# A change to a kernel

A Trainium2 kernel in raw Bass. Each change is traced through the code before it is run; then its result is given, and at the end why.

## The inputs

From the reference program:

~~~python
kernel_name = 'mk_gnn_resnorm_d1_gnn_r8_6ab0a4'
_drawn_inputs = setup_inputs
def setup_inputs(seed: int=0):
    np.random.seed(seed)
    _w = jnp.asarray
    def _rec_inputs():
        import jax
        import jax.numpy as jnp
        _gk = jax.random.key(seed)
        x = -0.0005121 + 1.001 * jax.random.normal(jax.random.fold_in(_gk, 1), (6250, 64), jnp.float32)
        src = jax.random.randint(jax.random.fold_in(_gk, 2), (200000,), 0, 6250, jnp.int32)
        dst = jax.random.randint(jax.random.fold_in(_gk, 3), (200000,), 0, 6250, jnp.int32)
        _o = jnp.argsort(dst, stable=True)
        src = src[_o]
        dst = dst[_o]
        return (x, src, dst)
    x, src, dst = _rec_inputs()
    def _L0_gnn_setup():
        import jax, jax.numpy as jnp
        import numpy as np
        N_NODES = 6250
        N_EDGES = 100000
        IN_CH = 64
        HID = 128
        OUT_CH = 64
        BN_EPS = 1e-05
        key = jax.random.key(seed)
        k = jax.random.split(key, 6)
        x = jax.random.normal(k[0], (N_NODES, IN_CH), dtype=jnp.float32)
        edge_index = jax.random.randint(k[1], (2, N_EDGES), 0, N_NODES, dtype=jnp.int64)
        gamma = jnp.ones((IN_CH,), dtype=jnp.float32)
        beta = jnp.zeros((IN_CH,), dtype=jnp.float32)
        W1 = jax.random.normal(k[2], (2 * IN_CH, HID), dtype=jnp.float32) * 0.05
        b1 = jnp.zeros((HID,), dtype=jnp.float32)
        W2 = jax.random.normal(k[3], (HID, OUT_CH), dtype=jnp.float32) * 0.05
        b2 = jnp.zeros((OUT_CH,), dtype=jnp.float32)
        return {'x': x, 'edge_index': edge_index, 'gamma': gamma, 'beta': beta, 'W1': W1, 'b1': b1, 'W2': W2, 'b2': b2}
    _L0_gnn_all = _L0_gnn_setup()
    _L0_gnn_in = {k: v for k, v in _L0_gnn_all.items() if k in ('gamma', 'beta', 'W1', 'b1', 'W2', 'b2')}
    del _L0_gnn_all
    return {'x': x, 'src': src, 'dst': dst, 'L0_gnn_gamma': _L0_gnn_in['gamma'], 'L0_gnn_beta': _L0_gnn_in['beta'], 'L0_gnn_W1': _L0_gnn_in['W1'], 'L0_gnn_b1': _L0_gnn_in['b1'], 'L0_gnn_W2': _L0_gnn_in['W2'], 'L0_gnn_b2': _L0_gnn_in['b2']}
def setup_inputs(seed=0):
    import zlib
    import numpy as np
    out = dict(_drawn_inputs(seed))
    spreads = {'L0_gnn_gamma': (1.0, 0.2),
     'L0_gnn_beta': (0.0, 0.504),
     'L0_gnn_b1': (0.0, 0.1),
     'L0_gnn_b2': (0.0, 0.1)}
    factors = {}
    for name, (base, spread) in spreads.items():
        noise = np.random.default_rng([zlib.crc32(name.encode()), seed]).standard_normal(out[name].shape)
        drawn = base * np.exp(spread * noise) if base else spread * noise
        out[name] = jnp.asarray(drawn.astype(out[name].dtype))
    for name, factor in factors.items():
        out[name] = (out[name] * factor).astype(out[name].dtype)
    return out
~~~

## The kernel

This version passes the check below. Parts that the changes do not touch are left out, as marked.

~~~python
import concourse.bass as bass
import concourse.mybir as mybir
import numpy as np
from contextlib import ExitStack
def edge_conv_program(nc, x, src, dst, gamma, beta, W1, b1, W2, b2, out):
    f32, i32, bf16 = mybir.dt.float32, mybir.dt.int32, mybir.dt.bfloat16
    ALU, ACT, AX = mybir.AluOpType, mybir.ActivationFunctionType, mybir.AxisListType
    P = 128
    N, C = x.shape
    E = src.shape[0]
    HID = W1.shape[1]
    C1 = C + 1
    TG = 4
    GE = TG * P
    WI = 2
    WE = WI * GE
    SL = 42
    NPC = 3
    SR = SL * NPC
    WB = 7
    NI = -(-E // (2 * WE)) * WI
    NW = -(-(NI // WI) // WB) * WB
    NI = NW * WI
    S = NW * WE
    BASE = (0, E - S)
    TILES = S // P
    SB = 112
    NB = TILES // SB
    PN, TN = P, -(-N // P)
    LR = N - (PN - 1) * TN
    XG = -(-TN // TG)
    TH = -(-TN // 2)
    AG = -(-TH // TG)
    AU = 2 * AG - (TN % 2 if TH % TG == 1 else 0)
    AS = 4
    NOH = 14
    AHEAD = 5
    PICKED = 29
    REST = 8
    NX = 12
    NXB = 8
    LEAD = (10.5, 5.0)
    NS = 4
    LB = NW - WB
    GROUPS = [(w, w + WB) for w in range(0, LB, WB)] + [(LB, NW - 2), (NW - 2, NW - 1), (NW - 1, NW)]
    ROWS = 64 + SL
    SCALE = -(2.0 ** 112)
    EPS = 1e-5
    FAR = 1.0e6
    GT = -(-E // P)
    ND = 6
    assert C == 64 and HID == P and S <= E < 2 * S and TILES == NB * SB and 0 < LR < TN and PN * TN <= N + SL and TN == 2 * TH - 1 and NW <= P
    assert E - S >= 1 and 2 * S - E >= GE and SB % TG == 0
    total = PICKED * TN
# ... lines 55 to 64 left out
    LAST = NI - 3
    LATE = NI - 6
# ... lines 67 to 69 left out
    def wide_rows(k):
        return k in gathered and gathered.index(k) >= NX
    def wide_slot(i):
        return (i + NX // 2) % NXB
    taken = [k for k in range(NI) if not wide_rows(k)]
    def progress(m):
        last = 8 * (len(gathered) - NX)
        step = gathered[NX] + (NI - gathered[NX]) * m / last
        return divmod(int(4 * (step - LEAD[0] + (LEAD[0] - LEAD[1]) * m / last)), 4)
    def sides(k):
        return 1 if k == 0 else 2
    def landed(g):
        return 16 * TG * sides(gathered[g])
    def wide_landed(i):
        return 16 * TG * 2 * (i // NXB + 1)
    HT = TG // 2
    HE = GE // 2
    keys_dram = nc.dram_tensor("keys_dram", [NW, 2 * WE], bf16, kind="Internal").ap()
    reset_dram = nc.dram_tensor("reset_dram", [NW, 2 * WE], bf16, kind="Internal").ap()
    a_dram = nc.dram_tensor("a_dram", [N + SL, NPC, HID], bf16, kind="Internal").ap()
    b_dram = nc.dram_tensor("b_dram", [P * TN, HID], f32, kind="Internal").ap()
    xp_dram = nc.dram_tensor("xp_dram", [N + SL, C], f32, kind="Internal").ap()
    ctx = ExitStack()
    with ctx:
        def sb(name, shape, dt=f32):
            return ctx.enter_context(nc.sbuf_tensor(name, shape, dt))
        def pb(name, shape, dt=f32):
            return ctx.enter_context(nc.psum_tensor(name, shape, dt))
        def sem(name):
            return ctx.enter_context(nc.semaphore(name))
# ... lines 100 to 104 left out
        slot0 = sb("slot0", [P, 1])
        slot_row = sb("slot_row", [P, SL])
        slot_rep = sb("slot_rep", [1, SR])
        slot_key = sb("slot_key", [P, 1])
# ... lines 109 to 116 left out
        order_col = sb("order_col", [NW, 1])
        last_key = sb("last_key", [P, NI, TG, 2])
        first_a = sb("first_a", [1, 2, NW + 1], i32)
        first_o = sb("first_o", [1, 2, NW + 1], i32)
# ... lines 121 to 172 left out
        onehot = best[0:SR, 3 * GE:5 * GE].bitcast(bf16).rearrange("p (u h e) -> p u h e", u=2, h=2)
        pick = best[:, 5 * GE:5 * GE + 2 * TG * 2 * SL].rearrange("p (u n s) -> p u n s", u=2, s=SL)
        a_st = oh[:, :, :].rearrange("p n e -> p (n e)")[:, 0:2 * AS * TG * NPC * HID]\
            .rearrange("p (s t h w c) -> p s t h w c", s=AS, t=TG, h=2, w=NPC)
# ... lines 177 to 201 left out
        ps_acc = pb("ps_acc", [P, GE])
# ... lines 203 to 205 left out
        acc_v = ps_acc[0:ROWS, 0:WB * C1].rearrange("p (w c) -> p w c", c=C1)
        slots_ps = ps_acc[:, GE - SL:GE]
        slots_v = slots_ps.rearrange("p (a n) -> p a n", a=1).to_broadcast([P, TG * 2, SL])
        ps_xt = [ps_x, ps_k]
        ps_a = [ps_x, ps_mr, ps_k, ps_t]
# ... lines 211 to 219 left out
        X_PARTS = [(0, 3 * TG), (3 * TG, TH)]
        SRC_GROUPS = [(1, 3), (3, 5), (5, NB)]
        LAST_GROUPS = [(i, h) for i in range(WI) for h in range(2)]
# ... lines 223 to 252 left out
        oh_ready, segment_ps = sem("oh_ready"), sem("segment_ps")
        distance, onehot_ready, pick_ready = sem("distance"), sem("onehot_ready"), sem("pick_ready")
        x_ps, x_sb = sem("x_ps"), sem("x_sb")
        hid_ps, hid_sb = sem("hid_ps"), sem("hid_sb")
        msg_ps, turn_ps, run_ready = sem("msg_ps"), sem("turn_ps"), sem("run_ready")
        rows_sb = sem("rows_sb")
        acc_ps, added = sem("acc_ps"), sem("added")
# ... lines 260 to 266 left out
        def overlapped(ap, start, rows_, width, stride):
            return bass.AP(tensor=ap.tensor, offset=start, ap=[[stride, rows_], [1, width]])
        def unit_tiles(u):
            return min(TG, (TN + 1 - u % 2) // 2 - u // 2 * TG)
        def node_blocks(eng, body):
            with eng.Fori(0, N // P) as b:
                body(b, b * P)
            if N % P:
                body(N // P, N - P)
        def edge_tiles(eng, body):
            with eng.Fori(0, E // P) as i:
                body(i, i * P)
            if E % P:
                body(E // P, E - P)
        @block.sync
        def _(sp):
# ... lines 283 to 304 left out
            def load_src(m):
                if m > 0:
                    sp.wait_ge(node_key_ready, m)
                for h in range(2):
                    e0 = BASE[h] + picked[m] * GE
                    sp.dma_start(src_b[:, h * GE:(h + 1) * GE],
                                 src[e0:e0 + GE].rearrange("(a e) -> a e", a=1).to_broadcast([PN, GE])).then_inc(src_b_in, 16)
            sp.wait_ge(keys_ready, 2)
            sp.dma_start(keys_dram, keys[:, :, :].rearrange("w h e -> w (h e)")).then_inc(keys_out, 16)
            sp.wait_ge(reset_ready, 1)
            sp.dma_start(reset_dram, reset[:, :, :].rearrange("w h e -> w (h e)")).then_inc(keys_out, 16)
            sp.wait_ge(zeros_ready, 2)
            sp.dma_start(a_dram[PN * TN:N + SL, :, :].rearrange("n w c -> n (w c)"), zeros[0:N + SL - PN * TN, :]).then_inc(keys_out, 16)
            sp.dma_start(xp_dram[N:N + SL, :], zeros_f[0:SL, :]).then_inc(xp_out, 16)
            sp.wait_ge(src_f_ready, 2)
            load_src(0)
            def load_keys(w):
                s = w % NS
                sp.dma_start(kb[0:SR, s, :], keys_dram[w:w + 1, :].to_broadcast([SR, 2 * WE])).then_inc(key_in[s], 16)
            def load_resets(w):
                s = w % NS
                pair = bass.AP(tensor=reset_dram.tensor, offset=w * 2 * WE, ap=[[WE, 2], [0, C], [1, WE]])
                sp.dma_start(rb[:, s, :], pair).then_inc(rst_in[s], 16)
# ... lines 328 to 350 left out
            def starts(ap, last):
                _, firsts = nc.values_load_multi_w_load_instructions(
                    ap, engines=[mybir.EngineType.SP], min_val=0, max_val=last,
                    skip_runtime_bounds_check_because="in_order is set only where every start lies in 0..last")
                return firsts
            def load_table(w):
                s = w % NS
                firsts = starts(first_a[0:1, :, w], N)
                for h in range(2):
                    sp.dma_start(aw[:, s, h, :], a_dram[bass.ds(firsts[h], SL), :, :].rearrange("n w c -> (n w) c")).then_inc(aw_in[s], 16)
            def load_window(w):
                load_keys(w)
                load_table(w)
                load_resets(w)
            def load_nodes(b):
                if b > 0:
                    sp.wait_ge(xwin_used, b)
                for h in range(2):
                    firsts = starts(first_o[0:1, h, b * WB:(b + 1) * WB], N)
                    for p in range(WB):
                        sp.dma_start(xwin[h * 64:h * 64 + SL, p, :], xp_dram[bass.ds(firsts[p], SL), :]).then_inc(xwin_in, 16)
            def store_nodes(b):
                sp.wait_ge(y_ready, b + 1)
                for w in range(b * WB, (b + 1) * WB):
                    if w > 0:
                        sp.wait_ge(y_out, 32 * w)
                    firsts = starts(first_o[0:1, :, w], N - SL)
                    for h in range(2):
                        sp.dma_start(out[bass.ds(firsts[h], SL), :], y[h * 64:h * 64 + SL, w % WB, :]).then_inc(y_out, 16)
            with sp.If(windowed == 1):
                sp.wait_ge(weights_ready, 2)
# ... lines 382 to 415 left out
                def node_block(b, first):
                    sp.wait_ge(g_step, b * 6 + 2)
                    sp.dma_start(xblk[:, :], x[bass.ds(first, P), :]).then_inc(g_x_in, 16)
                    sp.wait_ge(g_y, b + 1)
                    sp.dma_start(out[bass.ds(first, P), :], yblk[:, :]).then_inc(g_out, 16)
# ... lines 421 to 423 left out
        def _(pool):
            pool.memset(ident[:, :], 0.0).then_inc(consts_ready, 1)
            pool.wait_ge(consts_ready, 1)
            pool.affine_select(out=ident[:, :], in_=ident[:, :], compare_op=ALU.not_equal, fill=1.0, base=0,
                               pattern=[[-1, P]], channel_multiplier=1).then_inc(consts_ready, 1)
            pool.iota(slot_row[:, :], pattern=[[1, SL]], base=1, channel_multiplier=0,
                      allow_small_or_imprecise_dtypes=True).then_inc(consts_ready, 1)
            pool.iota(slot_rep[:, :], pattern=[[1, SL], [0, NPC]], base=1, channel_multiplier=0,
                      allow_small_or_imprecise_dtypes=True).then_inc(consts_ready, 1)
            pool.iota(part_col[:, :], pattern=[[0, 1]], base=0, channel_multiplier=1,
# ... lines 434 to 437 left out
            def gather(g):
                k = gathered[g]
                b, q = divmod(k * TG, SB)
                for t in range(TG):
                    if (g, t) in tables_at:
                        pool.wait_ge(*tables_at[g, t])
                    for h in range(sides(k)):
                        pool.indirect_dma_start(xs[:, g, t, h, :], None, x[:, :],
                                                bass.IndirectOffsetOnAxis(ap=src_ix[:, b, q + t, h:h + 1], axis=0))\
                            .then_inc(rows_in[g], 16)
            def gather_wide(i):
# ... lines 449 to 453 left out
                if i >= NXB:
                    pool.wait_ge(wide_ps, i - NXB + 1)
                elif i >= NXB - NX // 2:
                    pool.wait_ge(x_ps, 2 * u + 2)
                b, q = divmod(k * TG, SB)
# ... lines 459 to 482 left out
                def scatter(p):
                    pool.indirect_dma_start(out[:, :], bass.IndirectOffsetOnAxis(ap=tail_ix[0:ROWS, p:p + 1], axis=0),
                                            y[:, p, :], None, bounds_check=nodes, oob_is_err=False).then_inc(tail_out, 16)
# ... lines 486 to 496 left out
                def edge_tile(i, first):
                    loaded = pool.to_reg(i * 48 + 48)
                    pool.wait_ge(src_ix_ready, 2)
                    pool.wait_ge(g_in, loaded)
                    for side in range(2):
                        pool.indirect_dma_start(pair[:, side, :], None, x[:, :],
                                                bass.IndirectOffsetOnAxis(ap=pair_ix[:, side:side + 1], axis=0)).then_inc(g_pair_in, 16)
                edge_tiles(pool, edge_tile)
        @block.scalar
        def _(act):
# ... lines 507 to 517 left out
            act.dma_start(b1c[:, :], b1.rearrange("(c a) -> c a", a=1)).then_inc(par_in, 16)
            act.dma_start(b2b[:, :], b2.rearrange("(a c) -> a c", a=1).to_broadcast([P, C])).then_inc(par_in, 16)
            act.sem_inc(g_out, 16)
            act.sem_inc(g_acc_sb, 1)
# ... lines 522 to 532 left out
            def x_hi_piece(g):
                t0, t1 = g * TG, min(TN, g * TG + TG)
                act.activation(xtab[0:PN, t0:t1, 0, :], xn[0:PN, t0:t1, :], ACT.Copy).then_inc(x_hi, 1)
# ... lines 536 to 540 left out
            def split_hi(u):
                n = unit_tiles(u)
                act.wait_ge(a_ps, u // 2 + 1)
                if u >= 2 * AS and u % 2 == 0:
                    act.wait_ge(a_out[u // 2 % AS], 32 * (u // (2 * AS)))
                act.activation(a_st[0:PN, u // 2 % AS, 0:n, u % 2, 0, :],
                               ps_a[u % 4][0:PN, 0:n * HID].rearrange("p (t c) -> p t c", c=HID), ACT.Copy).then_inc(a_hi, 1)
            def split_mid(u):
                n = unit_tiles(u)
                act.wait_ge(a_rest, u + 1)
                act.activation(a_st[0:PN, u // 2 % AS, 0:n, u % 2, 1, :],
                               ps_a[u % 4][0:PN, 0:n * HID].rearrange("p (t c) -> p t c", c=HID), ACT.Copy).then_inc(a_mid, 1)
# ... lines 553 to 559 left out
            for g in range(AG):
# ... lines 561 to 566 left out
                act.activation(b_st[g][0:PN, 0:n, 0, :], ps_a[2 * (AG + g) % 4][0:PN, 0:n * HID].rearrange("p (t c) -> p t c", c=HID),
                               ACT.Copy).then_inc(b_even, 1)
            last_v = last_key[:, :, :, :].rearrange("p (w i) t h -> p t w i h", i=WI)
            def last_piece(n, i, h):
                act.wait_ge(last_ps, n + 1)
                act.activation(last_v[:, :, :, i, h], last_keys_ps.rearrange("p (t w) -> p t w", w=NW), ACT.Copy).then_inc(last_ready, 1)
            def node_keys(m):
                act.wait_ge(src_b_in, 32 * m + 32)
                if m > 0:
                    act.wait_ge(node_ps, m)
                act.activation(node_key, src_b, ACT.Identity, bias=node0[0:PN, :]).then_inc(node_key_ready, 1)
            def window_onehot(k):
                w, i = divmod(k, WI)
                s = w % NS
                if i == 0:
                    act.wait_ge(key_in[s], 16 * (w // NS + 1))
                act.activation(onehot[:, k % 2, :, :],
                               kb[0:SR, s, :].rearrange("p (h e) -> p h e", h=2)[:, :, i * GE:(i + 1) * GE],
                               ACT.Abs, bias=minus_key[0:SR, :]).then_inc(distance, 1)
                act.wait_ge(distance, k + 1)
                act.activation(onehot[:, k % 2, :, :], onehot[:, k % 2, :, :], ACT.Relu, bias=ones[0:SR, 0:1],
                               scale=-1.0).then_inc(onehot_ready, 1)
# ... lines 589 to 598 left out
            with act.If(windowed == 1):
                def x_mid_piece(g):
                    t0, t1 = g * TG, min(TN, g * TG + TG)
                    act.wait_ge(x_rest, g + 1)
                    act.activation(xtab[0:PN, t0:t1, 1, :], xn[0:PN, t0:t1, :], ACT.Copy).then_inc(x_mid, 1)
                def norm_square(n, c0, c1):
                    act.wait_ge(end_step, n * ND + 4)
                    if n > 0:
                        act.wait_ge(y_out, 32 * WB * min(n, LB // WB))
                    act.activation(y[:, c0:c1, :], bias2[:, c0:c1, :], ACT.Square).then_inc(end_sq, 1)
                def norm_std(n, c0, c1):
                    act.wait_ge(end_step, n * ND + 5)
                    act.activation(norm[:, 3, c0:c1], norm[:, 2, c0:c1], ACT.Sqrt, bias=eps_col[0:ROWS, :], scale=1.0 / C).then_inc(end_std, 1)
                def take_x(k):
                    act.wait_ge(x_ps, gathered.index(k) + 1)
                    act.activation(xg[:, k % 2, :], ps_x[:, :], ACT.Copy).then_inc(x_sb, 1)
                def take_picked(k):
                    act.wait_ge(segment_ps, picked.index(k) + 1)
                    act.activation(xg[:, k % 2, :], ps_g[:, :], ACT.Copy).then_inc(x_sb, 1)
                def take_rows(j):
                    act.wait_ge(turn_ps, j + 1)
                    act.activation(rows[:, j % 2, :, 0:C], ps_t[:, :].rearrange("p (t c) -> p t c", c=C),
                                   ACT.Copy).then_inc(rows_sb, 1)
                def hidden(k):
                    act.wait_ge(hid_ps, k + 1)
                    act.activation(hid[:, k % 2, :, :], ps_h[:, :, :], ACT.Relu, bias=bias1[:, :]).then_inc(hid_sb, 1)
                def take_rows_half(f):
                    j, n0 = NI - 1, f * HT * 2
                    act.wait_ge(turn_ps, NI + f)
                    act.activation(rows[:, j % 2, n0:n0 + HT * 2, 0:C],
                                   ps_t[:, f * HE:(f + 1) * HE].rearrange("p (t c) -> p t c", c=C), ACT.Copy).then_inc(rows_sb, 1)
                def hidden_half(f):
                    act.wait_ge(hid_ps, NI + f)
                    act.activation(hid[:, (NI - 1) % 2, :, f * HE:(f + 1) * HE], ps_h[:, :, f * HE:(f + 1) * HE], ACT.Relu,
                                   bias=bias1[:, :]).then_inc(hid_sb, 1)
# ... lines 634 to 675 left out
                def edge_tile(i, first):
                    act.wait_ge(g_merged, i * P + 1)
                    act.dma_start(pair_ix[:, 0:1], src[bass.ds(first, P)].rearrange("(p a) -> p a", a=1)).then_inc(g_in, 16)
                    act.dma_start(pair_ix[:, 1:2], dst[bass.ds(first, P)].rearrange("(p a) -> p a", a=1)).then_inc(g_in, 16)
                    act.dma_start(dst_row[:, :], dst[bass.ds(first, P)].rearrange("(a e) -> a e", a=1)).then_inc(g_in, 16)
                    act.wait_ge(g_x_ps, i + 1)
                    act.activation(xf, ps_x[0:C, 0:2 * P], ACT.Copy).then_inc(g_x_sb, 1)
                    act.wait_ge(g_hid_ps, i + 1)
                    act.activation(hid[:, 0, 0, 0:P], ps_h[:, 0, 0:P], ACT.Relu, bias=bias1[:, :]).then_inc(g_hid_sb, 1)
                edge_tiles(act, edge_tile)
                def node_block(b, first):
                    act.wait_ge(g_acc_ps, b + 1)
                    act.wait_ge(g_step, b * 6 + 1)
                    act.activation(acc[:, :], ps_acc[:, 0:C1], ACT.Copy).then_inc(g_acc_sb, 1)
                    act.wait_ge(g_step, b * 6 + 11)
                    act.activation(cen_sq[:, :], cen[:, :], ACT.Square, accum_out=nrm[:, 2:3]).then_inc(g_sq, 1)
                    act.wait_ge(g_sq, b + 1)
                    act.activation(nrm[:, 3:4], nrm[:, 2:3], ACT.Sqrt, bias=eps_col[:, :], scale=1.0 / C).then_inc(g_std, 1)
                node_blocks(act, node_block)
        @block.vector
        def _(dve):
            done = [0]
            def chain(ins):
                done[0] += 1
                ins.then_inc(dve_step, 1)
                dve.wait_ge(dve_step, done[0])
# ... lines 702 to 759 left out
            def split_rest(u):
                n = unit_tiles(u)
                bank = ps_a[u % 4][0:PN, 0:n * HID].rearrange("p (t c) -> p t c", c=HID)
                dve.wait_ge(a_hi, u + 1)
                dve.tensor_tensor(bank, bank, a_st[0:PN, u // 2 % AS, 0:n, u % 2, 0, :], ALU.subtract).then_inc(a_rest, 1)
            def split_lo(u):
                n = unit_tiles(u)
                bank = ps_a[u % 4][0:PN, 0:n * HID].rearrange("p (t c) -> p t c", c=HID)
                dve.wait_ge(a_mid, u + 1)
                dve.tensor_tensor(a_st[0:PN, u // 2 % AS, 0:n, u % 2, 2, :], bank, a_st[0:PN, u // 2 % AS, 0:n, u % 2, 1, :],
                                  ALU.subtract).then_inc(a_lo, 1)
            def take_src(n):
                b0, b1 = SRC_GROUPS[n]
                dve.wait_ge(src_ps, n + 2)
                dve.tensor_copy(src_ix[:, b0:b1, :, :],
                                ps_src[(n + 1) % 2][:, 0:(b1 - b0) * 2 * SB].rearrange("p (b h q) -> p b q h", h=2, q=SB))\
                    .then_inc(src_ix_ready, 1)
# ... lines 777 to 793 left out
                    .then_inc(b_odd, 1)
            dve.wait_ge(bias_ps, 1)
            dve.tensor_tensor(bias1[:, :], ps_bias, b1c[:, :], ALU.add).then_inc(weights_ready, 1)
            dve.wait_ge(win_in, 32)
            chain(dve.memset(first_a[:, 0, 0:1], 0))
            chain(dve.tensor_copy(first_f[:, :, :], first_a[:, :, :]))
            dve.sem_inc(firsts_ready, 1)
            chain(dve.tensor_copy(first_o[:, :, :], first_a[:, :, :]))
            chain(dve.tensor_copy(first_o[:, 1, 0:1], first_a[:, 0, NW:NW + 1]))
            chain(dve.tensor_tensor(span[:, :, :], first_f[:, :, 1:NW + 1], first_f[:, :, 0:NW], ALU.subtract))
            chain(dve.tensor_reduce(order[:, 0:1], span[:, :, :].rearrange("a h w -> a (h w)"), AX.X, ALU.max))
            chain(dve.tensor_scalar(order[:, 1:2], order[:, 0:1], -1.0, float(SL - 1), ALU.mult, ALU.add))
            chain(dve.tensor_scalar(order[:, 0:1], dst_r[0:1, 1, GE:GE + 1], -1.0, -1.0, ALU.mult, ALU.add))
            chain(dve.tensor_tensor(order[:, 2:3], order[:, 0:1], first_f[:, 0, NW:NW + 1], ALU.add))
            chain(dve.tensor_scalar(order[:, 0:1], first_f[:, 0, LB - 1:LB], -1.0, -float(SL), ALU.mult, ALU.add))
            chain(dve.tensor_tensor(order[:, 3:4], order[:, 0:1], first_f[:, 0, NW:NW + 1], ALU.add))
            chain(dve.tensor_scalar(order[:, 4:5], first_f[:, 1, LB - 1:LB], -1.0, float(N - SL), ALU.mult, ALU.add))
            dve.wait_ge(order_ps, 1)
            chain(dve.tensor_scalar(order[:, 5:6], ps_order, -1.0, None, ALU.mult))
            chain(dve.tensor_reduce(order[:, 6:7], order[:, 1:6], AX.X, ALU.min))
            dve.tensor_scalar(in_order[:, :], order[:, 6:7], 0.0, None, ALU.is_ge).then_inc(flag_ready, 1)
            chain(dve.memset(ps_acc[:, 0:GE - SL], 0.0))
            chain(dve.tensor_copy(slots_ps, slot_row[:, :]))
            dve.wait_ge(tail_ps, 1)
            chain(dve.tensor_scalar(tail_f[0:ROWS, :], ps_tail[:, 0:WB], slot0[0:ROWS, :], None, ALU.add))
            chain(dve.tensor_tensor(tail_far[0:ROWS, :], tail_f[0:ROWS, :], ps_tail[:, 1:WB + 1], ALU.is_ge))
            dve.scalar_tensor_tensor(tail_ix[0:ROWS, :], tail_far[0:ROWS, :], FAR, tail_f[0:ROWS, :], ALU.mult, ALU.add).then_inc(tail_ready, 1)
            chain(dve.tensor_copy(win_pick[:, :], win_key[:, :]))
            chain(dve.tensor_scalar(win_pick[0:1, 1:2], first_f[:, 0, NW:NW + 1], -1.0, None, ALU.add))
            dve.wait_ge(b_ps, AG)
            for h in range(2):
                chain(dve.tensor_scalar(last_r[:, h, :], dst_r[:, h, 1:WE + 1], win_pick[:, h:h + 1], None, ALU.subtract))
                dve.scalar_tensor_tensor(last_r[:, h, :], step[:, h, 1:WE + 1], 0.0, last_r[:, h, :], ALU.is_gt, ALU.mult).then_inc(last_r_ready, 1)
            dve.wait_ge(keys_out, 48)
            for s in range(AS):
                dve.wait_ge(a_out[s], 32 * len(range(s, AG, AS)))
            dve.wait_ge(flag_ready, 1)
            windowed = dve.value_load(in_order[0:1, 0:1], min_val=0, max_val=1)
            with dve.If(windowed == 1):
                def take_nodes(m):
                    dve.wait_ge(node_key_ready, m + 1)
                    if m > 0:
                        dve.wait_ge(oh_ready, m * TN)
                    dve.tensor_copy(ps_k[0:PN, :], node_key.bitcast(f32)).then_inc(node_ps, 1)
                    dve.wait_ge(node_ps, m + 1)
                def x_rest_piece(g):
                    t0, t1 = g * TG, min(TN, g * TG + TG)
                    dve.wait_ge(x_hi, g + 1)
                    dve.tensor_tensor(xn[0:PN, t0:t1, :], xn[0:PN, t0:t1, :], xtab[0:PN, t0:t1, 0, :], ALU.subtract).then_inc(x_rest, 1)
                def x_lo_piece(g):
                    t0, t1 = g * TG, min(TN, g * TG + TG)
                    dve.wait_ge(x_mid, g + 1)
                    dve.tensor_tensor(xtab[0:PN, t0:t1, 2, :], xn[0:PN, t0:t1, :], xtab[0:PN, t0:t1, 1, :], ALU.subtract).then_inc(x_lo, 1)
                def node_onehot(n):
                    if n % TN == 0:
                        take_nodes(n // TN)
                    dve.tensor_scalar(oh[0:PN, n % NOH, :], node_keys_ps, n % TN + 0.5, None, ALU.is_equal).then_inc(oh_ready, 1)
                def add_bias(n, c0, c1):
                    wn = c1 - c0
                    dve.tensor_tensor(bias2[:, c0:c1, :], acc_v[:, c0:c1, C:C1].to_broadcast([ROWS, wn, C]),
                                      b2b[0:ROWS, :].rearrange("p (a c) -> p a c", a=1).to_broadcast([ROWS, wn, C]),
                                      ALU.mult).then_inc(added, 1)
                    dve.wait_ge(added, n * 2 + 1)
                    dve.tensor_tensor(sums[:, c0:c1, :], acc_v[:, c0:c1, 0:C], bias2[:, c0:c1, :], ALU.add).then_inc(added, 1)
                def norm_sum(n, c0, c1):
                    wn = c1 - c0
                    dve.wait_ge(added, n * 2 + 2)
                    dve.wait_ge(xwin_in, 32 * WB * min(n + 1, NW // WB))
                    dve.scalar_tensor_tensor(sums[:, c0:c1, :], sums[:, c0:c1, :], 0.0, xwin[:, c0:c1, :], ALU.max, ALU.add)\
                        .then_inc(end_step, 1)
                    dve.wait_ge(end_step, n * ND + 1)
                    dve.sem_inc(xwin_used, 1)
                    dve.tensor_reduce(norm[:, 0, c0:c1], sums[:, c0:c1, :], AX.X, ALU.add).then_inc(end_step, 1)
                    dve.wait_ge(end_step, n * ND + 2)
                    dve.tensor_scalar(norm[:, 1, c0:c1], norm[:, 0, c0:c1], 1.0 / C, None, ALU.mult).then_inc(end_step, 1)
                    dve.wait_ge(end_step, n * ND + 3)
                    dve.tensor_tensor(bias2[:, c0:c1, :], sums[:, c0:c1, :],
                                      norm[:, 1, c0:c1].rearrange("p (w a) -> p w a", a=1).to_broadcast([ROWS, wn, C]),
                                      ALU.subtract).then_inc(end_step, 1)
                def norm_var(n, c0, c1):
                    dve.wait_ge(end_sq, n + 1)
                    dve.tensor_reduce(norm[:, 2, c0:c1], y[:, c0:c1, :], AX.X, ALU.add).then_inc(end_step, 1)
                def norm_scale(n, c0, c1):
                    wn = c1 - c0
                    dve.wait_ge(end_std, n + 1)
                    dve.reciprocal(norm[:, 4, c0:c1], norm[:, 3, c0:c1]).then_inc(end_step, 1)
                    dve.wait_ge(end_step, n * ND + 6)
                    dve.tensor_tensor(y[:, c0:c1, :], bias2[:, c0:c1, :],
                                      norm[:, 4, c0:c1].rearrange("p (w a) -> p w a", a=1).to_broadcast([ROWS, wn, C]),
                                      ALU.mult).then_inc(y_ready, 1)
                def scan_half(f):
                    k, e0, e1 = NI - 1, f * HE, (f + 1) * HE
                    w, i = divmod(k, WI)
                    carry = runmax[:, k % 2, e0 - 1:e0] if f else runmax[:, (k + 1) % 2, GE - 1:GE]
                    dve.wait_ge(msg_ps, NI + f)
                    if f:
                        dve.wait_ge(run_ready, NI)
                    dve.tensor_tensor_scan(runmax[:, k % 2, e0:e1], rb[:, w % NS, i * GE + e0:i * GE + e1], ps_mr[:, e0:e1],
                                           carry, ALU.add, ALU.max).then_inc(run_ready, 1)
                n = 0
                for k in range(NI + 3):
                    upto = ahead[min(k, NI)]
                    early = max(n, upto - 4)
                    if k == NI + 2:
                        dve.wait_ge(acc_ps, 1)
                    elif k == NI + 1:
                        dve.wait_ge(turn_ps, NI + 1)
                    elif k >= 2:
                        dve.wait_ge(turn_ps, k - 1)
                    if k in ends:
                        add_bias(*ends[k])
                    if 2 <= k <= NI + 1:
                        if k == 2:
                            dve.wait_ge(last_ready, len(LAST_GROUPS))
                            chain(dve.memset(rows[:, :, :, C:C1], 1.0))
                        dve.tensor_tensor(pick[:, k % 2, :, :], slots_v,
                                          last_key[:, k - 2, :, :].rearrange("p t h -> p (t h)")
                                          .rearrange("p (n a) -> p n a", a=1).to_broadcast([P, TG * 2, SL]),
                                          ALU.is_equal).then_inc(pick_ready, 1)
                    if k - 1 in ends and k < NI - 1:
                        norm_var(*ends[k - 1])
                    if k - 2 in ends and k < NI - 1:
                        norm_scale(*ends[k - 2])
                    if k == NI:
                        norm_sum(*ends[NI])
                    if k == 1:
                        dve.wait_ge(b_out, 32 * (AG - 1))
                    for n in range(n, early):
                        node_onehot(n)
                    n = early
                    if 1 <= k < NI:
                        w, i = divmod(k - 1, WI)
                        s = w % NS
                        dve.wait_ge(msg_ps, k)
                        if i == 0:
                            dve.wait_ge(rst_in[s], 16 * (w // NS + 1))
                        dve.tensor_tensor_scan(runmax[:, (k - 1) % 2, :], rb[:, s, i * GE:(i + 1) * GE], ps_mr[:, :],
                                               runmax[:, k % 2, GE - 1:GE], ALU.add, ALU.max).then_inc(run_ready, 1)
                    for g in range(2 * k, min(2 * k + 2, XG)):
                        x_rest_piece(g)
                    for g in range(max(0, 2 * k - 2), min(2 * k, XG)):
                        x_lo_piece(g)
                    if k in ends and k != NI:
                        norm_sum(*ends[k])
                    for n in range(n, upto):
                        node_onehot(n)
                    n = upto
                    if k == NI - 1:
                        norm_var(*ends[k - 1])
                        norm_scale(*ends[k - 1])
                    if k == NI:
                        scan_half(0)
                        norm_var(*ends[k])
                        norm_scale(*ends[k])
                        scan_half(1)
                norm_var(*ends[NI + 2])
                norm_scale(*ends[NI + 2])
            with dve.Else():
                dve.wait_ge(node_key_ready, 1)
                dve.wait_ge(last_r_ready, 2)
                dve.memset(best[0:C, :], SCALE).then_inc(g_msg, 1)
                dve.memset(best[C:C1, :], 0.0).then_inc(g_msg, 1)
                dve.memset(msg[C:C1, :], 1.0).then_inc(g_msg, 1)
                def edge_tile(i, first):
                    dve.wait_ge(g_in, i * 48 + 48)
                    dve.tensor_scalar(col_row[:, :], dst_row[:, :], 1.0, None, ALU.add).then_inc(g_col, 1)
                    dve.wait_ge(g_msg_ps, i + 1)
                    dve.wait_ge(g_col, i + 1)
                    dve.tensor_copy(msg[0:C, :], ps_mr[0:C, 0:P]).then_inc(g_msg, 1)
                    with dve.Fori(0, P) as e:
                        node = dve.value_load(col_row[0:1, bass.ds(e, 1)], min_val=0, max_val=N)
                        dve.wait_ge(g_msg, i + 4)
                        dve.wait_ge(g_merged, i * P + e + 1)
                        dve.tensor_tensor(best[0:C1, bass.ds(node, 1)], best[0:C1, bass.ds(node, 1)], msg[:, bass.ds(e, 1)],
                                          ALU.max).then_inc(g_merged, 1)
                edge_tiles(dve, edge_tile)
                def node_block(b, first):
                    dve.wait_ge(g_merged, GT * P + 1)
                    dve.tensor_copy(msg[:, :], best[0:C1, bass.ds(first + 1, P)]).then_inc(g_block, 1)
                    n0 = b * 6 + 6
                    dve.wait_ge(g_acc_sb, b + 2)
                    dve.scalar_tensor_tensor(res[:, :], b2b[:, :], acc[:, C:C1], acc[:, 0:C], ALU.mult, ALU.add).then_inc(g_step, 1)
                    dve.wait_ge(g_x_in, b * 16 + 16)
                    dve.wait_ge(g_step, n0 + 1)
                    dve.scalar_tensor_tensor(res[:, :], res[:, :], 0.0, xblk[:, :], ALU.max, ALU.add).then_inc(g_step, 1)
                    dve.wait_ge(g_step, n0 + 2)
                    dve.tensor_reduce(nrm[:, 0:1], res[:, :], AX.X, ALU.add).then_inc(g_step, 1)
                    dve.wait_ge(g_step, n0 + 3)
                    dve.tensor_scalar(nrm[:, 1:2], nrm[:, 0:1], 1.0 / C, None, ALU.mult).then_inc(g_step, 1)
                    dve.wait_ge(g_step, n0 + 4)
                    dve.tensor_scalar(cen[:, :], res[:, :], nrm[:, 1:2], None, ALU.subtract).then_inc(g_step, 1)
                    dve.wait_ge(g_std, b + 1)
                    dve.reciprocal(nrm[:, 4:5], nrm[:, 3:4]).then_inc(g_step, 1)
                    dve.wait_ge(g_out, b * 16 + 16)
                    dve.wait_ge(g_step, n0 + 6)
                    dve.tensor_scalar(yblk[:, :], cen[:, :], nrm[:, 4:5], None, ALU.mult).then_inc(g_y, 1)
                node_blocks(dve, node_block)
        @block.tensor
        def _(pe):
            pe.wait_ge(consts_ready, 2)
            pe.wait_ge(src_f_ready, 1)
            for h in range(2):
                last = pe.transpose(ps_src[0][:, h * SB:(h + 1) * SB], src_f[:, h, 0, :], ident[0:SB, 0:SB])
            last.then_inc(src_ps, 1)
            for g in range(AG):
                q0, q1 = g * TG, min(TH, g * TG + TG)
                for n in range(2):
                    if q0 == X_PARTS[n][0]:
                        pe.wait_ge(x_in[n], 48)
                if g >= 2:
                    pe.wait_ge(xt_sb, g - 1)
                for q in range(q0, q1):
                    last = pe.transpose(ps_xt[g % 2][:, (q - q0) * PN:(q - q0 + 1) * PN], xn_v[0:PN, q, :], ident[0:PN, 0:PN])
                last.then_inc(xt_ps, 1)
            pe.wait_ge(fold_sum_ready, 2)
            pe.wait_ge(part_ready, 1)
            pe.matmul(ps_sum, fold, stat[:, AG:AG + 1], start=True, stop=True).then_inc(sum_ps, 1)
            pe.wait_ge(consts_ready, 4)
            pe.matmul(ps_slot, slot_rep[:, :], ones[0:1, 0:1], start=True, stop=True).then_inc(slot_ps, 1)
            pe.wait_ge(sq_ready, 1)
            pe.matmul(ps_var, fold, stat[:, AG + 2:AG + 3], start=True, stop=True).then_inc(var_ps, 1)
            def transpose_src(n):
                b0, b1 = SRC_GROUPS[n]
                for b in range(b0, b1):
                    for h in range(2):
                        c0 = ((b - b0) * 2 + h) * SB
                        last = pe.transpose(ps_src[(n + 1) % 2][:, c0:c0 + SB], src_f[:, h, b, :], ident[0:SB, 0:SB])
                last.then_inc(src_ps, 1)
            def table_tiles(g):
                q0, q1 = g * TG, min(TH, g * TG + TG)
                if g >= 2:
                    pe.wait_ge(a_lo, 2 * g - 2)
                for q in range(q0, q1):
                    for h in range(min(2, TN - 2 * q)):
                        last = pe.matmul(ps_a[(2 * g + h) % 4][0:PN, (q - q0) * HID:(q - q0 + 1) * HID],
                                         xt[h * C:(h + 1) * C, q * PN:(q + 1) * PN], w_ab[h * C:(h + 1) * C, :], start=True, stop=True)
                last.then_inc(a_ps, 1)
            pe.wait_ge(slot_key_ready, 1)
            pe.wait_ge(fold_ready, 1)
            table_tiles(0)
            pe.wait_ge(fold_ready, 2)
            pe.matmul(ps_bias, w_a[0:C, :], bn[0:C, 5:6], start=True, stop=True).then_inc(bias_ps, 1)
            for g in range(AG):
                if g + 1 < AG:
                    table_tiles(g + 1)
# ... lines 1039 to 1066 left out
            pe.matmul(ps_tail[0:64, :], ones[0:1, 0:64], first_f[:, 0, LB:NW + 1], start=True, stop=True)
            pe.matmul(ps_tail[64:ROWS, :], ones[0:1, 0:SL], first_f[:, 1, LB:NW + 1], start=True, stop=True).then_inc(tail_ps, 1)
            pe.wait_ge(weights_ready, 2)
            pe.wait_ge(tail_ready, 1)
# ... lines 1071 to 1073 left out
            with pe.If(windowed == 1):
                def select(n, upto):
                    for m in range(n, upto):
                        t = m % TN
                        if m < TN and (m % TG == 0 or m == n):
                            pe.wait_ge(x_lo, m // TG + 1)
                        pe.wait_ge(oh_ready, m + 1)
                        for w in range(NPC):
                            for h in range(2):
                                last = pe.matmul(ps_g[h * C:(h + 1) * C, :], xtab[0:PN, t, w, :], oh[0:PN, m % NOH, h * GE:(h + 1) * GE],
                                                 start=(t == 0 and w == 0), stop=(t == TN - 1 and w == NPC - 1))
                        if t == TN - 1:
                            last.then_inc(segment_ps, 1)
                def last_piece(m, i, h):
                    pe.wait_ge(last_r_ready, h + 1)
                    if m >= 1:
                        pe.wait_ge(last_ready, m)
                    for t in range(TG):
                        e0 = (i * TG + t) * P
                        last = pe.transpose(last_keys_ps[:, t * NW:(t + 1) * NW], last_r[:, h, e0:e0 + P], ident[0:NW, 0:NW])
                    last.then_inc(last_ps, 1)
                def rows_across(k):
                    g = gathered.index(k)
                    pe.wait_ge(rows_in[g], landed(g))
                    for t in range(TG):
                        last = pe.transpose(ps_x[:, t * P:(t + 1) * P], xs[:, g, t, :, :].rearrange("p h c -> p (h c)"), ident[:, :])
                    last.then_inc(x_ps, 1)
                pe.wait_ge(zeros_ready, 4)
                rows_across(0)
                def messages(j):
                    for h in range(2):
                        last = pe.matmul(ps_mr[h * C:(h + 1) * C, :], w2[:, :], hid[:, j % 2, h, :], start=True, stop=True)
                    last.then_inc(msg_ps, 1)
                def turn(j):
                    pe.wait_ge(run_ready, j + 1)
                    for t in range(TG):
                        last = pe.transpose(ps_t[:, t * P:(t + 1) * P], runmax[:, j % 2, t * P:(t + 1) * P], ident[:, :])
                    last.then_inc(turn_ps, 1)
                def rows_wide(k):
                    i = gathered.index(k) - NX
                    u = wide_slot(i)
                    pe.wait_ge(wide_in[u], wide_landed(i))
                    for h in range(2):
                        for t in range(TG):
                            last = pe.matmul(ps_h[:, h, t * P:(t + 1) * P], xb[:, u, t, h, :], ident[:, :], is_transpose=True,
                                             start=t == 0, stop=False)
                    last.then_inc(wide_ps, 1)
                def hidden_dst(k):
                    w, i = divmod(k, WI)
                    s = w % NS
                    if i == 0:
                        pe.wait_ge(aw_in[s], 32 * (w // NS + 1))
                    for h in range(2):
                        last = pe.matmul(ps_h[:, h, :], aw[:, s, h, :], onehot[:, k % 2, h, :], start=not wide_rows(k), stop=wide_rows(k))
                    if wide_rows(k):
                        last.then_inc(hid_ps, 1)
                def hidden_src(k):
                    for h in range(2):
                        last = pe.matmul(ps_h[:, h, :], w_xs[h * C:(h + 1) * C, :], xg[h * C:(h + 1) * C, k % 2, :],
                                         start=False, stop=True)
                    last.then_inc(hid_ps, 1)
                def sums_of(j):
                    w, i = divmod(j, WI)
                    p = w % WB
                    pe.wait_ge(pick_ready, j + 1)
                    for t in range(TG):
                        for h in range(2):
                            last = pe.matmul(ps_acc[h * 64:h * 64 + SL, p * C1:(p + 1) * C1], pick[:, j % 2, t * 2 + h, :],
                                             rows[:, j % 2, t * 2 + h, :], start=(i == 0 and t == 0),
                                             stop=(i == WI - 1 and t == TG - 1))
                    if j == NI - 1:
                        last.then_inc(acc_ps, 1)
                def hidden_layer(k):
                    if wide_rows(k):
                        rows_wide(k)
                        hidden_dst(k)
                    else:
                        hidden_dst(k)
                        hidden_src(k)
# ... lines 1153 to 1203 left out
                def messages_half(f):
                    pe.wait_ge(hid_sb, NI + f)
                    for h in range(2):
                        last = pe.matmul(ps_mr[h * C:(h + 1) * C, f * HE:(f + 1) * HE], w2[:, :],
                                         hid[:, (NI - 1) % 2, h, f * HE:(f + 1) * HE], start=True, stop=True)
                    last.then_inc(msg_ps, 1)
                def turn_half(f):
                    pe.wait_ge(run_ready, NI + f)
                    for t in range(f * HT, (f + 1) * HT):
                        last = pe.transpose(ps_t[:, t * P:(t + 1) * P], runmax[:, (NI - 1) % 2, t * P:(t + 1) * P], ident[:, :])
                    last.then_inc(turn_ps, 1)
                def sums_half(f):
                    j = NI - 1
                    p = j // WI % WB
                    pe.wait_ge(rows_sb, NI + f)
                    pe.wait_ge(pick_ready, NI)
                    for t in range(f * HT, (f + 1) * HT):
                        for h in range(2):
                            last = pe.matmul(ps_acc[h * 64:h * 64 + SL, p * C1:(p + 1) * C1], pick[:, j % 2, t * 2 + h, :],
                                             rows[:, j % 2, t * 2 + h, :], start=False, stop=t == TG - 1)
                    if f:
                        last.then_inc(acc_ps, 1)
# ... lines 1226 to 1236 left out
                def edge_tile(i, first):
                    gathered = pe.to_reg(i * 32 + 32)
                    pe.wait_ge(consts_ready, 4)
                    pe.wait_ge(g_pair_in, gathered)
                    for side in range(2):
                        last = pe.transpose(ps_x[0:C, side * P:(side + 1) * P], pair[:, side, :], ident[:, :])
                    last.then_inc(g_x_ps, 1)
                    pe.wait_ge(g_x_sb, i + 1)
                    pe.matmul(ps_h[:, 0, 0:P], w_xs[0:C, :], xf[:, 0:P], start=True, stop=False)
                    pe.matmul(ps_h[:, 0, 0:P], w_ab[0:C, :], xf[:, P:2 * P], start=False, stop=True).then_inc(g_hid_ps, 1)
                    pe.wait_ge(g_hid_sb, i + 1)
                    pe.matmul(ps_mr[0:C, 0:P], w2[:, :], hid[:, 0, 0, 0:P], start=True, stop=True).then_inc(g_msg_ps, 1)
                edge_tiles(pe, edge_tile)
                def node_block(b, first):
                    pe.wait_ge(g_acc_sb, b + 1)
                    pe.wait_ge(g_block, b + 1)
                    pe.transpose(ps_acc[:, 0:C1], msg[:, :], ident[0:C1, 0:C1]).then_inc(g_acc_ps, 1)
                node_blocks(pe, node_block)
_INS = ["x", "src", "dst", "L0_gnn_gamma", "L0_gnn_beta", "L0_gnn_W1", "L0_gnn_b1", "L0_gnn_W2", "L0_gnn_b2"]
def kernel(**inputs):
# ... lines 1257 to 1260 left out
    for name in _INS:
        a = np.ascontiguousarray(inputs[name])
        arrays[f"in_{name}"] = a
        args.append(nc.dram_tensor(f"in_{name}", a.shape, mybir.dt.from_np(a.dtype), kind="ExternalInput").ap())
    out = nc.dram_tensor("out_0", inputs["x"].shape, mybir.dt.float32, kind="ExternalOutput").ap()
# ... lines 1266 to 1269 left out
~~~

## The check

Each version is built for the chip and then run in the instruction-level simulator with its race detector on. The run must end, and the outputs must be finite and agree with the reference within bounds. A version can fail by a data race, a semaphore race, a deadlock, NaN or inf, wrong values, a read of memory that it has not written, or a refusal by the build. The simulator fills memory that was never written with NaN and refuses most reads of bytes that still belong to an earlier tile. The race detector takes semaphore waits and drains, with what follows from them, as order. Queue order serves between TensorE's matmuls and transposes, except in the row-tile case below; on another engine it does not order a compute instruction's write after an earlier compute instruction's read, whatever the distance. It also counts as data races, when nothing orders them, two engines on one PSUM bank and 32-partition quadrant, reads included; two matmuls from different row tiles of one tiling mode into one bank and quadrant; and two Pool instructions in which different Q7 cores both read or both write the same 16 partitions, the cores being counted from each operand's start partition. A wait on an engine's compute instruction covers its earlier compute instructions. Most reads of SBUF or PSUM bytes last written under another tensor's name are refused, padding included.

## Change 1, to the kernel above

~~~diff
--- before.py
+++ after.py
@@ -881,6 +881,11 @@
                     dve.tensor_tensor(y[:, c0:c1, :], bias2[:, c0:c1, :],
                                       norm[:, 4, c0:c1].rearrange("p (w a) -> p w a", a=1).to_broadcast([ROWS, wn, C]),
                                       ALU.mult).then_inc(y_ready, 1)
+                def pick_slots(j):
+                    dve.tensor_tensor(pick[:, j % 2, :, :], slots_v,
+                                      last_key[:, j, :, :].rearrange("p t h -> p (t h)")
+                                      .rearrange("p (n a) -> p n a", a=1).to_broadcast([P, TG * 2, SL]),
+                                      ALU.is_equal).then_inc(pick_ready, 1)
                 def scan_half(f):
                     k, e0, e1 = NI - 1, f * HE, (f + 1) * HE
                     w, i = divmod(k, WI)
@@ -896,20 +901,15 @@
                     early = max(n, upto - 4)
                     if k == NI + 2:
                         dve.wait_ge(acc_ps, 1)
-                    elif k == NI + 1:
-                        dve.wait_ge(turn_ps, NI + 1)
-                    elif k >= 2:
+                    elif 2 <= k <= NI:
                         dve.wait_ge(turn_ps, k - 1)
                     if k in ends:
                         add_bias(*ends[k])
-                    if 2 <= k <= NI + 1:
+                    if 2 <= k <= NI:
                         if k == 2:
                             dve.wait_ge(last_ready, len(LAST_GROUPS))
                             chain(dve.memset(rows[:, :, :, C:C1], 1.0))
-                        dve.tensor_tensor(pick[:, k % 2, :, :], slots_v,
-                                          last_key[:, k - 2, :, :].rearrange("p t h -> p (t h)")
-                                          .rearrange("p (n a) -> p n a", a=1).to_broadcast([P, TG * 2, SL]),
-                                          ALU.is_equal).then_inc(pick_ready, 1)
+                        pick_slots(k - 2)
                     if k - 1 in ends and k < NI - 1:
                         norm_var(*ends[k - 1])
                     if k - 2 in ends and k < NI - 1:
@@ -943,6 +943,7 @@
                         norm_scale(*ends[k - 1])
                     if k == NI:
                         scan_half(0)
+                        pick_slots(NI - 1)
                         norm_var(*ends[k])
                         norm_scale(*ends[k])
                         scan_half(1)
~~~

### Trace

1. Hunks in diff order, no judgement.
 - Hunk 1 adds `pick_slots(j)`: it writes `pick[:, j % 2]`, reads `slots_v` and `last_key[:, j]`, and increments `pick_ready`.
 - Hunk 2 drops the branch `elif k == NI + 1: dve.wait_ge(turn_ps, NI + 1)`. It limits the `turn_ps` wait and the pick to `2 <= k <= NI`, and calls `pick_slots(k - 2)`.
 - Hunk 3 adds `pick_slots(NI - 1)` at k = NI, after `scan_half(0)` and before `norm_var(*ends[k])`.

2. Sizes. E = 200000, GE = 512, WI = 2, WE = 1024. E/2048 = 97.66, which rounds up to 98 and gives an NI of 196. NW is 98 rounded up to a multiple of WB = 7, which is 98. So NI = 196 and LB = 91. The last groups are (91, 96), (96, 97) and (97, 98).

3. Are the index and parity of the helper the same as before? The old pick at k wrote `pick[:, k % 2]` from `last_key[:, k - 2]`. The new one with j = k - 2 writes `pick[:, (k - 2) % 2]`, the same slot. k = 2 gives j = 0, slot 0; k = 100 gives j = 98, slot 0; k = 196 gives j = 194, slot 0. The moved call has j = 195, slot 1, and the old call at k = 197 also used slot 1. `NI - 1` is inside `last_key`'s NI. These agree.

4. Does the count of `pick_ready` hold? Before, k = 2..197 gave 196 increments. Now k = 2..196 gives 195 and the moved call gives the 196th, still in order on one queue. `sums_of(j)` waits for j + 1, and `sums_half` waits for NI = 196. No wait is starved. The moved call itself has no wait, so it adds no cycle.

5. Which uses depended on the removed `turn_ps` wait at k = 197? With k = 197, `add_bias` would need 197 in `ends`. The definition of `ends` is left out, but `ends[NI]` and `ends[NI + 2]` are the two indexed at the tail, which fits a key equal to the last chunk plus 3. Chunk 193 closes window 96 (key 196) and chunk 195 closes window 97 (key 198). The scan branch needs k < NI. At 197 the only printed work that used the wait was the pick. At k = 198 `acc_ps` is waited for as before, which covers the last `add_bias`.

6. Is slot 1 of `pick` free when the moved call writes it? Its last reader is `sums_of(193)`. At k = 196 `add_bias(*ends[196])` reads the accumulator of window 96, whose last writer is also `sums_of(193)`. The only printed wait ahead of it is `turn_ps >= 195`, the completion of `turn(194)`. So the passing version needs `sums_of(193)` to stand before `turn(194)` on TensorE, assuming the key in step 5. The moved call is later on VectorE than that wait, so the write after read in SBUF is covered by it.

7. The operand `slots_v` is not in SBUF. It comes from `slots_ps = ps_acc[:, GE - SL:GE]`, columns 470..511 of `ps_acc`. `ps_acc` is [128, 512] fp32, 2048 bytes per partition, exactly one bank. `sums_of` writes `ps_acc[h * 64:h * 64 + SL, ...]`, partitions 0..41 and 64..105 of that same bank. The Trainium skill's PSUM page says two engines on one bank and 32-partition quadrant collide even at disjoint columns. So each pick must be ordered against every `sums_of`, in addition to the rows of `pick` it replaces.

8. How do the ordinary picks satisfy that? At a middle trip, k = 100, the wait is `turn_ps >= 99`, that is `turn(98)`. By the order of step 6 `sums_of(97)` is before it on TensorE, so all earlier accumulation is finished. The next accumulation is `sums_of(98)`, which has `pe.wait_ge(pick_ready, j + 1)` = 99, the increment of this pick. Thus pick 98 lies strictly between the accumulations of 97 and 98. The old last pick used the same idea: `turn_ps >= 197` (second half turned) before it, and `sums_half` waiting for `pick_ready` 196 after it.

9. Now the tail. At k = 196 VectorE passes `turn_ps >= 195`, runs `add_bias`, then `pick_slots(194)`, raising `pick_ready` to 195. That releases `sums_of(194)` as soon as its rows are in SBUF. VectorE then runs `norm_sum(*ends[NI])` and `scan_half(0)`, whose wait is `msg_ps >= 196`, and next issues `pick_slots(195)`, which reads the `ps_acc` bank. Does anything place `sums_of(194)` wholly before or after this read?

10. After: `sums_of(194)` waits for `pick_ready >= 195`, not 196, so it is not held back by pick 195. If `turn_half(0)` stands ahead of it on TensorE, its `run_ready >= 196` wait covers `scan_half(0)`, which precedes the moved pick in issue order. That does not cover the pick either.

11. Before: VectorE's waits ahead of the moved pick are `turn_ps` 195, `msg_ps` 196, `xwin_in` and its own `added` and `end_step`. `sums_of(194)` cannot precede `turn(194)`, since its rows come from `take_rows(194)`, which waits for `turn_ps >= 195`. The sole candidate is `msg_ps` 196, from `messages_half(0)`. It would serve only if TensorE issues `sums_of(194)` before `messages_half(0)`. That order sits in left-out lines 1153 to 1203 or 1226 to 1236.

12. Which order do the printed lines suggest? `messages_half(1)` writes the bank of `ps_mr` that `scan_half(0)` reads, so it must come after `run_ready` 196. Hence `messages_half(0)` is followed by a gap on TensorE while VectorE scans, and the accumulation of 194 fits there. Putting `sums_of(194)` ahead of `messages_half(0)` would make the last chunk's messages wait for that accumulation. In steady trips `sums_of(k - 3)` is before `turn(k - 2)`, so `sums_of(194)` naturally comes before the turn of chunk 195, likely after trip 196's messages. The old wait for `turn_ps` 197 also fits that. The placement is inferred rather than printed.

13. The remaining additions: between `scan_half(0)` and `scan_half(1)` the scan carry in `runmax` is not touched by the pick. The operands have the same shapes and dtypes as before, with a single PSUM input (`slots_v`) and `last_key` in SBUF, so the build has no new reason to refuse. `last_key` was waited for at k = 2. `norm_var` keeps its own `end_sq` wait.

14. Weighing. Indices, counts, the slot reuse in SBUF and progress hold. The riskiest access is the moved read of `slots_ps`, with `sums_of(194)` released by pick 194 and writing the same bank and quadrants. The removed `turn_ps >= NI + 1` wait was the printed order for it, and only an unprinted early position of `sums_of(194)` would replace it. The forecast is a data race by PSUM bank conflict on `ps_acc`; values would probably stay right, since the columns are disjoint.

Verdict before the run: it fails with a data race (chance of passing: 22 in 100).

### Result

The version failed with a data race.

~~~text
PsumBankConflict: PSUM bank conflict (core 0): DVE READ(ps_acc) and the earlier PE WRITE(ps_acc) both use PSUM bank 4, partitions 0-31, and nothing orders them: the earlier instruction is PE instruction #13175 and engine DVE is only synchronized with PE instructions through #13168.
Prior Instruction I-31294 :  PE Matmult out=[dt.float32@ps_acc_set+390:[[512, 42], [1, 65]]] in=[dt.float32@best_set+5510:[[6251, 128], [1, 65]], dt.float32@best_set+2812:[[6251, 128], [1, 42]]] start_tensor_calc=False stop_tensor_calc=False tile_size=(128, 64) tile_position=(0, 0) 
Current Instruction I-15337 : DVE TensorTensor out=[dt.float32@best_set+2896:[[6251, 128], [1, 336]]] in=[dt.float32@ps_acc_set+470:[[512, 128], [0, 8], [1, 42]], dt.float32@last_key_set+1560:[[1568, 128], [1, 8], [0, 42]]] op=AluOpType.is_equal  update:S[pick_ready]++1
~~~

## Trying a fix

Steps 9 to 11 found it: offset 390 is 6 * 65, window 97 in `sums_of(194)`; DVE's write at 2896 is slot 1, pick 195. DVE's bound, PE #13168, comes from `msg_ps` 196. `sums_of(194)` must wait for pick 195 too.

~~~diff
--- before.py
+++ after.py
@@ -1137,5 +1137,5 @@
                     w, i = divmod(j, WI)
                     p = w % WB
-                    pe.wait_ge(pick_ready, j + 1)
+                    pe.wait_ge(pick_ready, NI if j == NI - 2 else j + 1)
                     for t in range(TG):
                         for h in range(2):
~~~

Pick 195 then reads the bank after `turn_ps` 195, which covers `sums_of(193)`, and before `sums_of(194)` starts. The new risk is a cycle: pick 195 stands behind `scan_half(0)`, which needs `messages_half(0)`. The message shows `msg_ps` 196 did not cover `sums_of(194)`, so those messages precede it on TensorE and no cycle forms. The count still ends at 196. A left-out dependency remains the main doubt. Chance of passing: 92 in 100.

The patched version passed the check.

The run confirms that holding `sums_of(194)` for pick 195 orders both accesses and that no deadlock follows; the patched version was not run on a chip. It cures the fault and keeps all of the change. It gives up the overlap of that accumulation with `scan_half(0)`. That #13168 "comes from `msg_ps` 196" was a guess at left-out lines; the message shows only that this wait reaches no further.

## Why change 1 failed

The deciding rule is one bank and 32-partition quadrant, whatever the columns; the message and the Trainium skill's PSUM page state it. Before the change, the last pick came after `turn_ps` reached `NI + 1`, which covered `sums_of(194)` where it stands before the last `turn_half` on TensorE, likely in left-out lines. A chip would be harmed if the two overlapped: the page reports status 1004 and mostly wrong data for colliding reads.

The trace in hindsight. Steps 9 to 11 decided it. Step 14's "values would probably stay right, since the columns are disjoint" is false for a chip: the PSUM page reports the collision at disjoint columns too, and says that colliding readers mostly get wrong data. The failing run reported only the race, so it does not test the values. Step 12 placed `sums_of(194)` after `messages_half(0)` by inference over left-out lines; the message bears that out, since its write lies beyond what the wait for `msg_ps` 196 had covered, and the patched version, which would deadlock in the other order, ran to its end. Steps 5 and 6 rested on the left-out `ends`. The recounts hold: 196 picks, and `turn_ps` 195 and 197 as the waits around the tail. No second fault showed.

To carry over. When an access to a PSUM bank is moved and its wait dropped, as with this read of constants kept in an accumulator's bank, find the wait that orders it, before or after, against every access by another engine to the same bank and 32-partition quadrant, even where the columns are disjoint.
